# A change to a kernel

A Trainium2 kernel in raw Bass. Each change is traced through the code before it is run; then its result is given, and at the end why.

## The inputs

The reference program's inputs, by name, type and shape:

~~~text
L0_attn_x: float32 [2, 1024, 512]
L0_attn_log_decay: float32 [16]
L0_attn_Wq: float32 [512, 512]
L0_attn_Wk: float32 [512, 512]
L0_attn_Wv: float32 [512, 512]
L0_attn_Wo: float32 [512, 512]
L0_attn_Wg1: float32 [512, 32]
L0_attn_Wg2: float32 [32, 512]
L0_attn_norm_w: float32 [512]
L0_ffn_W1: float32 [2048, 512]
L0_ffn_W2: float32 [512, 2048]
L0_ffn_W3: float32 [2048, 512]
L1_attn_z: float32 [4, 512, 512]
L1_attn_W_bc: float32 [128, 512]
L1_attn_W_dt: float32 [512, 64]
L1_attn_b_dt: float32 [512]
L1_attn_A_log: float32 [512, 32]
L1_attn_D_param: float32 [512]
L1_ffn_w_gate_up: float32 [4096, 512]
L1_ffn_w_down: float32 [512, 2048]
~~~

## The kernel

This version passes the check below. Parts that the changes do not touch are left out, as marked.

~~~python
from contextlib import ExitStack
import concourse.bass as bass
from concourse import mybir
F32 = mybir.dt.float32
F32R = mybir.dt.float32r
BF16 = mybir.dt.bfloat16
ALU = mybir.AluOpType
ACT = mybir.ActivationFunctionType
P = 128
D = 512
KD = D // P
BATCH, SEQ = 2, 1024
TOK = BATCH * SEQ
TT = 512
NT = TOK // TT
TILES_PER_SEQ = SEQ // TT
HID = 2048
NH, HD = 16, 32
HPT = P // HD
CH = 128
CPT = TT // CH
NS = 32
RK = 64
# ... lines 24 to 27 left out
C_ID, C_MEAN, C_HEAD, C_HAD, C_DIFF, C_MASK, C_POS, C_BD = (i * P for i in range(8))
C_REV = 8 * P
C_M1, C_M2, C_EPS = C_REV + 1, C_REV + 2, C_REV + 3
# ... lines 31 to 33 left out
class Prog:
    def __init__(self, nc, ctx):
        self.nc, self.ctx = nc, ctx
    def sb(self, name, shape, dt=F32):
        return self.ctx.enter_context(self.nc.sbuf_tensor(name, shape, dt))
    def ps(self, name, shape, dt=F32):
        return self.ctx.enter_context(self.nc.psum_tensor(name, shape, dt))
    def sem(self, name):
        return self.nc.alloc_semaphore(name)
# ... lines 43 to 46 left out
def hadamard_phase(nc, const, w2n, aw_hi, aw_lo, w2h, cn, aw, x_dram, x, s_x):
    NC = HID // P
    STAGES = NC.bit_length() - 1
# ... lines 50 to 62 left out
        last = bufs[STAGES % 2]
# ... lines 64 to 66 left out
            def _(sp):
                sp.dma_start(a[:, :, :], w2n).then_inc(s_w2, 16)
                sp.dma_start(const[:, :], cn).then_inc(s_const, 16)
                for t in range(NT):
                    sp.dma_start(x[:, :, t * TT:(t + 1) * TT], x_dram[:, :, t * TT:(t + 1) * TT]).then_inc(s_x[t], 16)
                for i in range(4):
                    sp.wait_ge(s_lo, i)
                    sp.dma_start(aw_raw[:, 0], aw[i]).then_inc(s_aw, 16)
                for c in range(0, NC, 4):
                    sp.wait_ge(s_ev, c + 4)
                    sp.dma_start(w2h[:, c:c + 4, :], other[:, c:c + 4, :]).then_inc(s_out, 16)
                sp.wait_ge(s_out, 16 * (NC // 4))
            @block.vector
            def _(dve):
                dve.wait_ge(s_w2, 16)
                for s in range(STAGES):
                    h = 1 << s
                    src = bufs[s % 2][:, :, :].rearrange("p (g two h) d -> p g two (h d)", two=2, h=h)
                    dst = bufs[(s + 1) % 2][:, :, :].rearrange("p (g two h) d -> p g two (h d)", two=2, h=h)
                    if s:
                        dve.wait_ge(s_stage, 2 * s)
                    dve.tensor_tensor(dst[:, :, 0], src[:, :, 0], src[:, :, 1], ALU.add).then_inc(s_stage, 1)
                    dve.tensor_tensor(dst[:, :, 1], src[:, :, 0], src[:, :, 1], ALU.subtract).then_inc(s_stage, 1)
            @block.tensor
            def _(pe):
                pe.wait_ge(s_stage, 2 * STAGES)
                pe.wait_ge(s_const, 16)
                for c in range(NC):
                    if c >= 4:
                        pe.wait_ge(s_ev, c - 3)
                    pe.matmul(acc[:, c % 4], const[:, C_HAD:C_HAD + P], last[:, c, :]).then_inc(s_mm, 1)
            @block.scalar
            def _(act):
                for i in range(4):
                    act.wait_ge(s_aw, 16 * (i + 1))
                    act.copy(aw_hi[:, i], aw_raw[:, 0]).then_inc(s_hi, 1)
                for c in range(NC):
                    act.wait_ge(s_mm, c + 1)
                    act.mul(other[:, c, :], acc[:, c % 4], float(HID) ** -0.5).then_inc(s_ev, 1)
            @block.gpsimd
            def _(pool):
                for i in range(4):
                    pool.wait_ge(s_hi, i + 1)
                    pool.tensor_tensor(aw_lo[:, i], aw_raw[:, 0], aw_hi[:, i].bitcast(F32), ALU.subtract)\
                        .then_inc(s_lo, 1)
def attention_phase(nc, const, x, s_x, aw_hi, aw_lo, ld_tok, ld_feat, ld_cols, wg1_d, wg2_d, nw_d):
    with ExitStack() as ctx:
# ... lines 114 to 133 left out
        st = p.sb("state", [P, KD, CH])
# ... lines 135 to 144 left out
        s_dexp, s_dm = p.sem("decay_exp"), p.sem("decay_masked")
        s_xh, s_xl = p.sem("attn_xh"), p.sem("attn_xl")
        s_pj = p.sem("proj_done")
        s_at, s_dt = p.sem("proj_taken_by_act"), p.sem("proj_taken_by_dve")
# ... lines 149 to 161 left out
        TPS = TILES_PER_SEQ
# ... lines 163 to 166 left out
        with nc.Block() as block:
            @block.sync
            def _(sp):
                sp.dma_start(ldt, ld_tok).then_inc(s_sm, 16)
                sp.dma_start(ldf, ld_feat).then_inc(s_sm, 16)
                sp.dma_start(nw, nw_d).then_inc(s_sm, 16)
                sp.dma_start(kdec[:, :], ld_cols).then_inc(s_sm, 16)
                sp.dma_start(wg1[:, :, :], wg1_d).then_inc(s_sm, 16)
                sp.dma_start(wg2[:, :], wg2_d).then_inc(s_sm, 16)
            @block.tensor
            def _(pe):
                pe.wait_ge(s_sm, 96)
                def tile(b, u):
# ... lines 180 to 186 left out
                    def project(name, w, m):
                        out = bank(at[name] + m)
                        for k in range(KD):
                            mm = three_passes(pe, out, aw_hi[:, w, k, m * P:(m + 1) * P],
                                              aw_lo[:, w, k, m * P:(m + 1) * P],
                                              xh[:, k, :], xl[:, k, :], k == 0, k == KD - 1)
                        mm.then_inc(s_pj, 1)
# ... lines 194 to 198 left out
                    for c in range(CPT):
                        out = bank(at["v"] + c)
                        cs = slice(c * CH, (c + 1) * CH)
                        for k in range(KD):
                            mm = three_passes(pe, out, xh[:, k, cs], xl[:, k, cs],
# ... lines 204 to 206 left out
                    for k in range(KD):
                        mm = pe.matmul(g1_ps, wg1[:, k, :], x[:, k, bass.ts(t, TT)],
# ... lines 209 to 215 left out
                    for c in range(CPT):
                        out = bank(at["kT"] + c)
                        for m in range(KD):
                            mm = pe.transpose(out[:, m * P:(m + 1) * P], kT[:, m, c * CH:(c + 1) * CH],
                                              const[:, C_ID:C_ID + P])
                        mm.then_inc(s_pj, 1)
                    for c in range(CPT):
                        n = CPT * t + c
                        cs = slice(c * CH, (c + 1) * CH)
                        for j in range(HPT):
                            r = slice(j * HD, (j + 1) * HD)
                            pe.wait_ge(s_pr, HPT * n)
                            for m in range(KD):
                                mm = pe.matmul(scores[:, j, m, :], kT[r, m, cs], qT[r, m, cs])
# ... lines 230 to 238 left out
                        for m in range(KD):
                            mm = pe.matmul(u_ps[:, m, :], kd[:, c, m * P:(m + 1) * P], v[:, c, m * P:(m + 1) * P])
                        mm.then_inc(s_u, 1)
                        for j in range(HPT):
                            pe.wait_ge(s_pr, HPT * n + j + 1)
                            for m in range(KD):
                                h = m * HPT + j
                                mm = pe.matmul(o_ps[j * HD:(j + 1) * HD, m, :], v[:, c, h * HD:(h + 1) * HD],
# ... lines 247 to 260 left out
            def _(act):
                act.wait_ge(s_sm, 96)
                for j in range(HPT):
                    for m in range(KD):
                        h = m * HPT + j
                        act.activation(dmask[:, j, m, :], const[:, C_DIFF:C_DIFF + P], ACT.Exp,
                                       scale=ldt[:, h:h + 1]).then_inc(s_dexp, 1)
                for m in range(KD):
                    act.activation(qdec[:, m, :], const[:, C_POS:C_POS + P], ACT.Exp,
                                   scale=ldf[:, m:m + 1]).then_inc(s_dexp, 1)
                act.activation(kdec[:, :], kdec[:, :], ACT.Exp,
                               scale=const[:, C_REV:C_REV + 1]).then_inc(s_dexp, 1)
# ... lines 273 to 275 left out
                with act.Fori(0, NT) as t:
# ... lines 277 to 291 left out
                    for m in range(KD):
# ... lines 293 to 295 left out
                        act.activation(sd[:, m % 2], proj[:, (at["norm"] + m) % 2], ACT.Sqrt,
                                       bias=const[:, C_EPS:C_EPS + 1]).then_inc(s_at, 1)
# ... lines 298 to 300 left out
            def _(dve):
# ... lines 302 to 358 left out
                with dve.Fori(0, BATCH) as b:
                    dve.wait_ge(s_st, (SEQ // CH + 1) * b)
                    dve.memset(st[:, :, :], 0.0).then_inc(s_st, 1)
                    with dve.Fori(0, TPS) as u:
                        tile(b, u)
def layernorm_phase(nc, const, tag, x, xh=None, xl=None, out=None):
    with ExitStack() as ctx:
# ... lines 366 to 371 left out
        s_m, s_c, s_q, s_v, s_s, s_r, s_x, s_h, s_l, s_o = (p.sem(f"{tag}_{n}") for n in (
            "mean", "centred", "squares", "var", "sd", "rstd", "x", "hi", "lo", "stored"))
        with nc.Block() as block:
            def tiles(eng, stages):
                with eng.Fori(0, NT // 2) as i:
                    for stage in stages:
                        for s in range(2):
                            stage(2 * i + s, s, 2 * i)
            @block.tensor
            def _(pe):
                def means(t, s, done):
                    pe.wait_ge(s_c, done)
                    for k in range(KD):
                        mm = pe.matmul(mean[:, s], const[:, C_MEAN:C_MEAN + P], x[:, k, bass.ts(t, TT)],
                                       start=(k == 0), stop=(k == KD - 1))
                    mm.then_inc(s_m, 1)
                def variances(t, s, done):
                    pe.wait_ge(s_q, t + 1)
                    pe.wait_ge(s_s, done)
                    for k in range(KD):
                        mm = pe.matmul(var[:, s], const[:, C_MEAN:C_MEAN + P], sq[:, s, k, :],
                                       start=(k == 0), stop=(k == KD - 1))
                    mm.then_inc(s_v, 1)
                tiles(pe, [means, variances])
            @block.vector
            def _(dve):
                def centre(t, s, done):
                    dve.wait_ge(s_m, t + 1)
                    dve.wait_ge(s_x, done)
                    dve.wait_ge(s_q, done)
                    dve.tensor_tensor(xc[:, s], x[:, :, bass.ts(t, TT)],
                                      mean[:, s].unsqueeze(1).to_broadcast([P, KD, TT]),
                                      ALU.subtract).then_inc(s_c, 1)
                def scale(t, s, done):
                    dve.wait_ge(s_s, t + 1)
                    dve.reciprocal(sd[:, s], sd[:, s]).then_inc(s_r, 1)
                    dve.wait_ge(s_r, t + 1)
                    dve.tensor_tensor(x[:, :, bass.ts(t, TT)], xc[:, s],
                                      sd[:, s].unsqueeze(1).to_broadcast([P, KD, TT]), ALU.mult).then_inc(s_x, 1)
                tiles(dve, [centre, scale])
            @block.scalar
            def _(act):
                def square(t, s, done):
                    act.wait_ge(s_c, t + 1)
                    act.wait_ge(s_v, done)
                    act.activation(sq[:, s], xc[:, s], ACT.Square).then_inc(s_q, 1)
                def root(t, s, done):
                    act.wait_ge(s_v, t + 1)
                    act.wait_ge(s_x, done)
                    act.activation(sd[:, s], var[:, s], ACT.Sqrt, bias=const[:, C_EPS:C_EPS + 1]).then_inc(s_s, 1)
                def high(t, s, done):
                    act.wait_ge(s_x, t + 1)
                    act.copy(xh[:, :, bass.ts(t, TT)], x[:, :, bass.ts(t, TT)]).then_inc(s_h, 1)
                tiles(act, [square, root] + ([high] if xh is not None else []))
            if xh is not None:
                @block.gpsimd
                def _(pool):
                    with pool.Fori(0, NT) as t:
                        pool.wait_ge(s_h, t + 1)
                        pool.tensor_tensor(xl[:, :, bass.ts(t, TT)], x[:, :, bass.ts(t, TT)],
                                           xh[:, :, bass.ts(t, TT)].bitcast(F32), ALU.subtract).then_inc(s_l, 1)
            if out is not None:
                @block.sync
                def _(sp):
                    with sp.Fori(0, NT) as t:
                        sp.wait_ge(s_x, t + 1)
                        sp.dma_start(out[:, :, bass.ts(t, TT)], x[:, :, bass.ts(t, TT)]).then_inc(s_o, 16)
                    sp.wait_ge(s_o, 16 * NT)
def ffn_phase(nc, tag, x, xh, xl, w13_d, w2_d):
    with ExitStack() as ctx:
# ... lines 442 to 455 left out
        s_raw, s_wh, s_wl = (p.sem(f"{tag}_{n}") for n in ("w_in", "w_hi", "w_lo"))
        s_gu, s_s, s_h, s_hh, s_hl, s_y, s_add = (p.sem(f"{tag}_{n}") for n in (
            "gate_up_done", "silu_done", "h_done", "h_hi", "h_lo", "y_done", "y_added"))
        NQ = NT * HC
        with nc.Block() as block:
            @block.sync
            def _(sp):
                with sp.Fori(0, NG) as g:
                    sp.wait_ge(s_wl, 2 * g)
                    sp.dma_start(raw13[:, :, :, :].rearrange("p a k n -> p (a k n)"), w13_d[:, g, :]).then_inc(s_raw, 16)
                    sp.dma_start(raw2[:, :, :].rearrange("p c d -> p (c d)"), w2_d[:, g, :]).then_inc(s_raw, 16)
            @block.gpsimd
            def _(pool):
                with pool.Fori(0, NG // 2) as gp:
                    for slot in range(2):
                        g = gp * 2 + slot
                        pool.wait_ge(s_wh, 2 * g + 2)
                        pool.tensor_tensor(w13l[:, slot], raw13[:, :, :, :], w13h[:, slot].bitcast(F32),
                                           ALU.subtract).then_inc(s_wl, 1)
                        pool.tensor_tensor(w2l[:, slot], raw2[:, :, :], w2h[:, slot].bitcast(F32),
                                           ALU.subtract).then_inc(s_wl, 1)
            @block.tensor
            def _(pe):
                def gate_up(g, t, c, slot):
                    q = (g * NT + t) * HC + c
                    pe.wait_ge(s_h, q + 1)
                    for a, out in ((0, gate), (1, up)):
                        for k in range(KD):
                            cs = slice(c * P, (c + 1) * P)
                            mm = three_passes(pe, out[:, c], w13h[:, slot, a, k, cs], w13l[:, slot, a, k, cs],
                                              xh[:, k, bass.ts(t, TT)], xl[:, k, bass.ts(t, TT)],
                                              k == 0, k == KD - 1)
                    mm.then_inc(s_gu, 1)
                def down(g, t, c, slot):
                    q = (g * NT + t) * HC + c
                    pe.wait_ge(s_hl, q + 1)
                    if c == 0:
                        pe.wait_ge(s_add, g * NT + t)
                    for m in range(KD):
                        ms = slice(m * P, (m + 1) * P)
                        mm = three_passes(pe, y[:, m], w2h[:, slot, c, ms], w2l[:, slot, c, ms],
                                          hh[:, c], hl[:, c], c == 0, c == HC - 1)
                    mm.then_inc(s_y, 1)
                def tile(g, t, slot, before):
                    gate_up(g, t, 0, slot)
                    if before is not None:
                        down(*before)
                    gate_up(g, t, 1, slot)
                    down(g, t, 0, slot)
# ... lines 505 to 517 left out
            def _(act):
                def split(g, slot):
                    act.wait_ge(s_raw, 32 * g + 32)
                    act.wait_ge(s_y, HC + NQ * (g - 1) if not isinstance(g, int) or g else 0)
                    act.copy(w13h[:, slot], raw13[:, :, :, :]).then_inc(s_wh, 1)
                    act.copy(w2h[:, slot], raw2[:, :, :]).then_inc(s_wh, 1)
                def tile(g, t):
                    for c in range(HC):
                        q = (g * NT + t) * HC + c
                        act.wait_ge(s_gu, q + 1)
                        act.wait_ge(s_h, q + 1)
                        act.activation(sg[:, c], gate[:, c], ACT.Silu).then_inc(s_s, 1)
                        act.wait_ge(s_h, q + HC + 1)
                        act.wait_ge(s_y, q + 1)
                        act.copy(hh[:, c], h[:, c]).then_inc(s_hh, 1)
# ... lines 533 to 540 left out
                split(0, 0)
                with act.Fori(0, NG // 2 - 1) as gp:
                    groups(gp, False)
                groups(NG // 2 - 1, True)
            @block.vector
            def _(dve):
                dve.sem_inc(s_h, HC)
                dve.sem_inc(s_y, HC)
                def hidden(g, t, c):
                    q = (g * NT + t) * HC + c
                    dve.wait_ge(s_s, q + 1)
                    dve.tensor_tensor(h[:, c], sg[:, c], up[:, c], ALU.mult).then_inc(s_h, 1)
                    dve.wait_ge(s_h, q + HC + 1)
                    dve.wait_ge(s_hh, q + 1)
                    dve.wait_ge(s_y, q + 1)
                    dve.tensor_tensor(hl[:, c], h[:, c], hh[:, c].bitcast(F32), ALU.subtract).then_inc(s_hl, 1)
                def add(g, t):
                    dve.wait_ge(s_y, HC + (g * NT + t + 1) * HC)
                    dve.tensor_tensor(x[:, :, bass.ts(t, TT)], x[:, :, bass.ts(t, TT)], y[:, :, :],
                                      ALU.add).then_inc(s_add, 1)
                def tile(g, t, before):
                    hidden(g, t, 0)
                    if before is not None:
                        dve.wait_ge(s_add, before[0] * NT + before[1])
                        add(*before)
                    hidden(g, t, 1)
                def groups(gp, first):
                    for slot in range(2):
                        g = gp * 2 + slot
                        tile(g, 0, None if first and slot == 0 else (g - 1, NT - 1))
                        with dve.Fori(1, NT) as t:
                            tile(g, t, (g, t - 1))
                groups(0, True)
# ... lines 574 to 790 stand in the diff
    s_x = [nc.alloc_semaphore(f"x_in{t}") for t in range(NT)]
    with ExitStack() as ctx:
        p = Prog(nc, ctx)
        const = p.sb("const", [P, CW])
        x = p.sb("x", [P, KD, TOK])
        with ExitStack() as attn:
            q = Prog(nc, attn)
            aw_hi = q.sb("attn_w_hi_sb", [P, 4, KD, D], F32R)
            aw_lo = q.sb("attn_w_lo_sb", [P, 4, KD, D], F32R)
            hadamard_phase(nc, const, w2n, aw_hi, aw_lo, w2h, cn, aw, x_d, x, s_x)
            attention_phase(nc, const, x, s_x, aw_hi, aw_lo, ld_tok, ld_feat, ld_cols, wg1_d, wg2_d, nw_d)
        with ExitStack() as parts:
            q = Prog(nc, parts)
            xh, xl = q.sb("x_hi0", [P, KD, TOK], F32R), q.sb("x_lo0", [P, KD, TOK], F32R)
# ... lines 805 to 811 stand in the diff
            layernorm_phase(nc, const, "ln2", x, xh, xl)
            ffn_phase(nc, "ffn1", x, xh, xl, w13b, w2b)
        layernorm_phase(nc, const, "ln3", x, out=out)
def kernel(**inputs):
    import ml_dtypes
    import numpy as np
    import concourse.bacc as bacc
    from concourse.bass_utils import run_bass_kernel_spmd
    def rows(w):
        return np.ascontiguousarray(w.reshape(w.shape[0] // P, P, w.shape[1]).transpose(1, 0, 2))
    def grouped(w1t, w3t):
        both = np.stack([rows(w1t), rows(w3t)], axis=1).reshape(P, 2, KD, NG, GW)
        return np.ascontiguousarray(both.transpose(0, 3, 1, 2, 4)).reshape(P, NG, 2 * KD * GW)
    n = {k: np.asarray(v) for k, v in inputs.items()}
    f = np.float32
    i = np.arange(P)
    const = np.zeros((P, CW), f)
    const[:, C_ID:C_ID + P] = np.eye(P)
    const[:, C_MEAN:C_MEAN + P] = 1.0 / D
    const[:, C_HEAD:C_HEAD + P] = (i[:, None] // HD == i[None] // HD) / HD
    had = np.ones((1, 1))
    while len(had) < P:
        had = np.block([[had, had], [had, -had]])
    const[:, C_HAD:C_HAD + P] = had
    const[:, C_DIFF:C_DIFF + P] = np.maximum(i[None] - i[:, None], 0)
# ... lines 837 to 840 left out
    const[:, C_M1] = -(i >= NS).astype(f)
    const[:, C_M2] = -(i >= 2 * NS).astype(f)
    const[:, C_EPS] = EPS
    sel = np.zeros((3 * NS, NS, P), ml_dtypes.bfloat16)
    for s in range(NS):
        sel[s::NS, s] = 1
    ld = n["L0_attn_log_decay"]
    wbc = n["L1_attn_W_bc"].T
    wb, wc = wbc[:, RK:RK + NS], wbc[:, RK + NS:]
    arrays = {
        "x_t": rows(n["L0_attn_x"].reshape(TOK, D).T),
        "const": const,
        "w2a_t": rows(n["L0_ffn_W2"].T),
        "attn_w": np.stack([rows(n[f"L0_attn_{w}"]) for w in ("Wq", "Wk", "Wv", "Wo")]),
        "ld_tok": np.ascontiguousarray(np.broadcast_to(ld, (P, NH))),
        "ld_feat": np.ascontiguousarray(np.repeat(ld, HD).reshape(KD, P).T),
        "ld_cols": np.ascontiguousarray(np.broadcast_to(np.repeat(ld, HD), (P, D))),
        "wg1": rows(n["L0_attn_Wg1"]),
        "wg2": np.ascontiguousarray(n["L0_attn_Wg2"]),
# ... lines 860 to 866 stand in the diff
        "w13b": grouped(n["L1_ffn_w_gate_up"][:HID].T, n["L1_ffn_w_gate_up"][HID:].T),
        "w2b": rows(n["L1_ffn_w_down"].T).reshape(P, NG, HC * D),
    }
    nc = bacc.Bacc("TRN2", target_bir_lowering=False, num_devices=1)
    args = [nc.dram_tensor(f"in_{k}", a.shape, mybir.dt.from_np(a.dtype), kind="ExternalInput").ap()
            for k, a in arrays.items()]
    out = nc.dram_tensor("out_t", (P, KD, TOK), F32, kind="ExternalOutput").ap()
    program(nc, *args, out)
    r = run_bass_kernel_spmd(nc, [{f"in_{k}": a for k, a in arrays.items()}], core_ids=[0])
    got = r.results[0]["out_t"]
    return np.ascontiguousarray(got.transpose(2, 1, 0)).reshape(BATCH, SEQ, D)
~~~

## The check

Each version is built for the chip and then run in the instruction-level simulator with its race detector on. The run must end, and the outputs must be finite and agree with the reference within bounds. A version can fail by a data race, a semaphore race, a deadlock, NaN or inf, wrong values, a read of memory that it has not written, or a refusal by the build. The simulator fills memory that was never written with NaN and refuses most reads of bytes that still belong to an earlier tile. The race detector takes semaphore waits and drains, with what follows from them, as order. Queue order serves between TensorE's matmuls and transposes, except in the row-tile case below; on another engine it does not order a compute instruction's write after an earlier compute instruction's read, whatever the distance. It also counts as data races, when nothing orders them, two engines on one PSUM bank and 32-partition quadrant, reads included; two matmuls from different row tiles of one tiling mode into one bank and quadrant; and two Pool instructions in which different Q7 cores both read or both write the same 16 partitions, the cores being counted from each operand's start partition. A wait on an engine's compute instruction covers its earlier compute instructions. Most reads of SBUF or PSUM bytes last written under another tensor's name are refused, padding included.

## Change 1, to the kernel above

~~~diff
--- before.py
+++ after.py
@@ -574,217 +574,285 @@
                 with dve.Fori(1, NG // 2) as gp:
                     groups(gp, False)
                 add(NG - 1, NT - 1)
-def scan_phase(nc, const, x, sel_d, wbc_d, wdt_d, fp_d):
-    HALVES, HF = 2, KD // 2
+def scan_prepare_phase(nc, const, x, sel, feat, a, delta, du, parts, sel_d, wbc_d, wdt_d, fp_d):
     with ExitStack() as ctx:
         p = Prog(nc, ctx)
-        sel = p.sb("selectors", [3 * NS, NS, P], BF16)
-        wbc = p.sb("w_bc", [P, KD, RK + 6 * NS])
+        bdt = feat[:, 0:KD]
+        wbc = p.sb("w_bc", [P, KD, 2, P])
         wdt = p.sb("w_dt", [RK, D])
-        feat = p.sb("scan_feat", [P, 2 * KD])
-        bdt, dpar = feat[:, 0:KD], feat[:, KD:2 * KD]
-        a = p.sb("a_neg", [P, KD, NS])
-        rank = p.sb("rank", [RK, TT])
-        soft = p.sb("soft", [P, KD, TT])
-        delta = p.sb("delta", [P, KD, TT])
-        du = p.sb("du", [P, KD, TT])
-        bc_hi = p.sb("bc_hi", [3 * NS, 2, TT], BF16)
-        bc_r = p.sb("bc_rest", [3 * NS, 2, TT])
-        parts = p.sb("bc_parts", [3 * NS, 2, TT], BF16)
-        bs = p.sb("b_spread", [P, 2, TT])
-        db = p.sb("d_b", [P, 2, HF, TT])
-        hs = p.sb("h_states", [P, 2, HF, TT])
-        hc = p.sb("h_times_c", [P, 2, HF, TT])
-        hlast = p.sb("h_last", [P, KD, NS])
-        tmp = p.sb("y_tmp", [P, TT])
-        b_ps = p.ps("b_ps", [P, 2, TT])
-        c_ps = p.ps("c_ps", [P, 2, TT])
-        da = p.ps("decay", [P, HF, TT])
-        y = p.ps("scan_y", [P, HF, TT])
-        names = ("in", "a", "rank_mm", "rank", "bc_mm", "split", "dt_mm", "abs", "relu", "soft", "delta", "du",
-                 "b_mm", "c_mm", "b_spread", "decay", "db", "h", "hlast", "hc", "ysum", "ytmp", "yout", "zero")
-        (s_in, s_a, s_rm, s_r, s_bm, s_sp, s_dm, s_ab, s_re, s_so, s_de, s_du, s_b, s_c, s_bs, s_da, s_db,
-         s_h, s_hl, s_hc, s_y, s_yt, s_yo, s_z) = (p.sem(f"scan_{n}") for n in names)
-        STEPS = HALVES * NS
-        TPS = TILES_PER_SEQ
-        SPLIT = 5
-        def steps(eng, t, body, after_half=None):
-            for half in range(HALVES):
-                for n in range(2):
-                    body(STEPS * t + NS * half + n, n, half, n, n == 0)
-                with eng.Fori(1, NS // 2) as i:
-                    for u in range(2):
-                        body(STEPS * t + NS * half + 2 * i + u, u, half, 2 * i + u, False)
-                if after_half:
-                    after_half(half)
+        rank = p.sb("rank", [RK, 2, TT])
+        soft = p.sb("soft", [P, 2, KD, TT])
+        bc_hi = p.sb("bc_hi", [3 * NS, 2, 2, TT], BF16)
+        bc_r = p.sb("bc_rest", [3 * NS, 2, 2, TT])
+        bc = p.ps("bc_rank", [P, 2, 2, TT])
+        dt = p.ps("dt", [P, KD, TT])
+        s_in, s_a, s_bc, s_r, s_dt, s_ab, s_re, s_so, s_de, s_du, s_sp, s_pt = (p.sem(f"prep_{n}") for n in (
+            "in", "a", "bc_mm", "rank", "dt_mm", "abs", "relu", "soft", "delta", "du", "split", "parts"))
+        RH = RK // 2
+        def tiles(eng, stages):
+            with eng.Fori(0, NT // 2) as i:
+                for stage in stages:
+                    for s in range(2):
+                        stage(2 * i + s, s, 2 * i)
         with nc.Block() as block:
             @block.sync
             def _(sp):
-                sp.dma_start(sel[:, :, :], sel_d).then_inc(s_in, 16)
-                sp.dma_start(wbc[:, :, :], wbc_d).then_inc(s_in, 16)
+                sp.dma_start(wbc[:, :, :, :], wbc_d).then_inc(s_in, 16)
                 sp.dma_start(wdt[:, :], wdt_d).then_inc(s_in, 16)
                 sp.dma_start(feat[:, :], fp_d[:, 0:2 * KD]).then_inc(s_in, 16)
                 sp.dma_start(a[:, :, :], fp_d[:, 2 * KD:].rearrange("p (k n) -> p k n", k=KD)).then_inc(s_in, 16)
+                sp.dma_start(sel[:, :, :], sel_d).then_inc(s_in, 16)
+                sp.wait_ge(s_in, 80)
             @block.tensor
             def _(pe):
                 pe.wait_ge(s_in, 80)
-                with pe.Fori(0, NT) as t:
-                    pe.wait_ge(s_yo, HF * HALVES * t)
-                    for k in range(KD):
-                        mm = pe.matmul(y[0:RK, 0], wbc[:, k, 0:RK], x[:, k, bass.ts(t, TT)],
-                                       start=(k == 0), stop=(k == KD - 1))
-                    mm.then_inc(s_rm, 1)
-                    pe.wait_ge(s_h, HF * STEPS * t + HF)
+                def project(t, s, done):
+                    pe.wait_ge(s_r, 2 * done)
+                    pe.wait_ge(s_sp, 2 * done)
                     for i in range(2):
                         for k in range(KD):
-                            cs = slice(RK + 3 * NS * i, RK + 3 * NS * (i + 1))
-                            mm = pe.matmul(da[0:3 * NS, i], wbc[:, k, cs], x[:, k, bass.ts(t, TT)],
+                            mm = pe.matmul(bc[:, s, i], wbc[:, k, i, :], x[:, k, bass.ts(t, TT)],
                                            start=(k == 0), stop=(k == KD - 1))
-                        mm.then_inc(s_bm, 1)
-                    pe.wait_ge(s_r, t + 1)
-                    for m in range(KD):
-                        if m < 2:
-                            pe.wait_ge(s_r, t + 1)
-                        else:
-                            pe.wait_ge(s_re, KD * t + m - 1)
-                        pe.matmul(y[:, m % 2], wdt[:, m * P:(m + 1) * P], rank[:, :]).then_inc(s_dm, 1)
-                    def sum_states(s, slot, start):
-                        pe.wait_ge(s_hc, s + 3)
-                        for f in range(HF):
-                            mm = pe.matmul(y[:, f], const[:, C_ID:C_ID + P], hc[:, slot, f, :],
-                                           start=start, stop=True, skip_group_check=True)
-                        mm.then_inc(s_y, 1)
-                    def body(s, slot, half, n, first):
-                        pe.wait_ge(s_bs, s + 1)
-                        if first:
-                            pe.wait_ge(s_sp, SPLIT * t + SPLIT)
-                        pe.matmul(b_ps[:, slot], sel[:, n, :], parts[:, 0, :]).then_inc(s_b, 1)
-                        pe.wait_ge(s_hc, s + 1)
-                        pe.matmul(c_ps[:, slot], sel[:, n, :], parts[:, 1, :]).then_inc(s_c, 1)
-                        if first:
-                            return
-                        if isinstance(n, int) and n == 1:
-                            if half == 0:
-                                pe.wait_ge(s_re, KD * t + KD)
-                            pe.wait_ge(s_yo, HF * (HALVES * t + half))
-                        sum_states(s - 1, 1 - slot, isinstance(n, int) and n == 1)
-                    def tail(half):
-                        sum_states(STEPS * t + NS * (half + 1) - 1, 1, False)
-                    steps(pe, t, body, tail)
+                        mm.then_inc(s_bc, 1)
+                def step_size(t, s, done):
+                    pe.wait_ge(s_r, 2 * t + 2)
+                    for m in range(KD):
+                        pe.wait_ge(s_re, KD * done + (m + 1 if s else 0))
+                        pe.matmul(dt[:, m], wdt[:, m * P:(m + 1) * P], rank[:, s]).then_inc(s_dt, 1)
+                tiles(pe, [project, step_size])
             @block.scalar
             def _(act):
                 act.wait_ge(s_in, 80)
                 act.activation(a[:, :, :], a[:, :, :], ACT.Exp).then_inc(s_a, 1)
                 act.wait_ge(s_a, 1)
                 act.mul(a[:, :, :], a[:, :, :], -1.0).then_inc(s_a, 1)
+                def ranks(t, s, done):
+                    act.wait_ge(s_bc, 2 * t + 2)
+                    act.wait_ge(s_dt, KD * done)
+                    for i in range(2):
+                        act.copy(rank[i * RH:(i + 1) * RH, s], bc[P - RH:P, s, i]).then_inc(s_r, 1)
+                def magnitude(t, s, done):
+                    act.wait_ge(s_de, done)
+                    for m in range(KD):
+                        act.wait_ge(s_dt, KD * t + m + 1)
+                        act.activation(soft[:, s, m, :], dt[:, m], ACT.Abs, bias=bdt[:, m:m + 1]).then_inc(s_ab, 1)
+                def exponent(t, s, done):
+                    act.wait_ge(s_ab, KD * t + KD)
+                    act.activation(soft[:, s], soft[:, s], ACT.Exp, scale=-1.0).then_inc(s_so, 1)
+                def logarithm(t, s, done):
+                    act.wait_ge(s_so, 2 * done + s + 1)
+                    act.activation(soft[:, s], soft[:, s], ACT.Ln, bias=1.0).then_inc(s_so, 1)
+                tiles(act, [ranks, magnitude, exponent, logarithm])
                 act.wait_ge(s_a, 2)
-                with act.Fori(0, NT) as t:
-                    act.wait_ge(s_rm, t + 1)
-                    act.copy(rank[:, :], y[0:RK, 0]).then_inc(s_r, 1)
-                    act.wait_ge(s_de, t)
-                    for m in range(KD):
-                        act.wait_ge(s_dm, KD * t + m + 1)
-                        act.activation(soft[:, m, :], y[:, m % 2], ACT.Abs, bias=bdt[:, m:m + 1]).then_inc(s_ab, 1)
-                    act.wait_ge(s_ab, KD * t + KD)
-                    act.activation(soft[:, :, :], soft[:, :, :], ACT.Exp, scale=-1.0).then_inc(s_so, 1)
-                    act.wait_ge(s_so, 2 * t + 1)
-                    act.activation(soft[:, :, :], soft[:, :, :], ACT.Ln, bias=1.0).then_inc(s_so, 1)
-                    act.wait_ge(s_du, t + 1)
-                    act.wait_ge(s_sp, SPLIT * t + SPLIT)
-                    def body(s, slot, half, n, first):
-                        act.wait_ge(s_b, s + 1)
-                        act.wait_ge(s_db, s + 1)
-                        act.copy(bs[:, slot], b_ps[:, slot]).then_inc(s_bs, 1)
-                        for f in range(HF):
-                            act.wait_ge(s_h, HF * s + f + 1)
-                            act.activation(da[:, f], delta[:, HF * half + f, :], ACT.Exp,
-                                           scale=a[:, HF * half + f, bass.ds(n, 1)]).then_inc(s_da, 1)
-                        act.wait_ge(s_h, HF * s + 2 * HF)
-                        act.copy(hlast[:, HF * half:HF * (half + 1), bass.ds(n, 1)],
-                                 hs[:, slot, :, TT - 1:TT]).then_inc(s_hl, 1)
-                    steps(act, t, body)
+            @block.vector
+            def _(dve):
+                dve.memset(parts[:, :, NT * TT:], 0.0).then_inc(s_pt, 1)
+                def first(t, s, done):
+                    dve.wait_ge(s_r, 2 * t + 2)
+                    dve.wait_ge(s_pt, done + 1)
+                    dve.tensor_copy(bc_hi[:, s], bc[0:3 * NS, s]).then_inc(s_sp, 1)
+                def first_rest(t, s, done):
+                    dve.wait_ge(s_sp, 2 * done + s + 1)
+                    dve.scalar_tensor_tensor(out=bc_r[:, s], in0=bc_hi[:, s], scalar=const[0:3 * NS, C_M1:C_M1 + 1],
+                                             in1=bc[0:3 * NS, s], op0=ALU.mult, op1=ALU.add).then_inc(s_sp, 1)
+                def second(t, s, done):
+                    dve.wait_ge(s_sp, 2 * done + s + 3)
+                    dve.tensor_copy(bc_hi[:, s], bc_r[:, s]).then_inc(s_mid, 1)
+                def second_rest(t, s, done):
+                    dve.wait_ge(s_mid, t + 1)
+                    dve.scalar_tensor_tensor(out=bc_r[:, s], in0=bc_hi[:, s], scalar=const[0:3 * NS, C_M2:C_M2 + 1],
+                                             in1=bc_r[:, s], op0=ALU.mult, op1=ALU.add).then_inc(s_rest, 1)
+                def third(t, s, done):
+                    dve.wait_ge(s_rest, t + 1)
+                    dve.tensor_copy(parts[:, :, bass.ts(t, TT)], bc_r[:, s]).then_inc(s_pt, 1)
+                def positive(t, s, done):
+                    for m in range(KD):
+                        dve.wait_ge(s_ab, KD * t + m + 1)
+                        dve.tensor_scalar(delta[:, m, bass.ts(t, TT)], dt[:, m], bdt[:, m:m + 1], 0.0,
+                                          ALU.add, ALU.max).then_inc(s_re, 1)
+                def softplus(t, s, done):
+                    dve.wait_ge(s_re, KD * t + KD)
+                    dve.wait_ge(s_so, 2 * done + s + 3)
+                    dve.tensor_tensor(delta[:, :, bass.ts(t, TT)], delta[:, :, bass.ts(t, TT)], soft[:, s],
+                                      ALU.add).then_inc(s_de, 1)
+                s_mid, s_rest = p.sem("prep_mid"), p.sem("prep_rest")
+                tiles(dve, [first, first_rest, second, second_rest, positive, third, softplus])
             @block.gpsimd
             def _(pool):
-                pool.sem_inc(s_bs, 2)
-                pool.sem_inc(s_db, 2)
                 with pool.Fori(0, NT) as t:
-                    pool.wait_ge(s_du, t + 1)
-                    def body(s, slot, half, n, first):
-                        pool.wait_ge(s_bs, s + 3)
-                        pool.wait_ge(s_hl, s + 1)
-                        pool.tensor_tensor(db[:, slot], du[:, HF * half:HF * (half + 1), :],
-                                           bs[:, slot].unsqueeze(1).to_broadcast([P, HF, TT]),
-                                           ALU.mult).then_inc(s_db, 1)
-                    steps(pool, t, body)
+                    pool.wait_ge(s_de, t + 1)
+                    pool.tensor_tensor(du[:, :, bass.ts(t, TT)], delta[:, :, bass.ts(t, TT)],
+                                       x[:, :, bass.ts(t, TT)], ALU.mult).then_inc(s_du, 1)
+def scan_phase(nc, const, x, sel, feat, a, delta, du, parts):
+    HF = KD // 2
+    SEGS = TILES_PER_SEQ * 2
+    Q = 4
+    with ExitStack() as ctx:
+        p = Prog(nc, ctx)
+        dpar = feat[:, KD:2 * KD]
+        bs = p.sb("b_spread", [P, Q, TT])
+        db = p.sb("d_b", [P, Q, HF, TT])
+        hs = p.sb("h_states", [P, 2, HF, TT])
+        hc = p.sb("h_times_c", [P, 2, HF, TT])
+        hlast = p.sb("h_last", [P, KD, NS])
+        tmp = p.sb("y_tmp", [P, HF, TT])
+        b_ps = p.ps("b_ps", [P, 2, TT])
+        c_ps = p.ps("c_ps", [P, 2, TT])
+        da = p.ps("decay", [P, HF, TT])
+        y = p.ps("scan_y", [P, HF, TT])
+        names = ("b_mm", "c_mm", "b_spread", "decay", "db", "h", "hlast", "hc", "ysum", "ytmp", "yout", "zero",
+                 "go_act", "go_pool")
+        s_b, s_c, s_bs, s_da, s_db, s_h, s_hl, s_hc, s_y, s_yt, s_yo, s_z, s_ga, s_gp = (p.sem(f"scan_{n}") for n in names)
+        C_BS, C_DB, C_H, C_HL, C_HC = 2, Q, Q * HF, 2, 2
+        class Step:
+            def __init__(self, b, seg, n, known):
+                self.b, self.seg, self.n, self.known = b, seg, n, known
+                self.s = SEGS * NS * b + NS * seg + n
+                self.half = seg % 2
+                self.t = TILES_PER_SEQ * b + seg // 2
+            def after(self, k):
+                if self.known and self.n + k >= NS:
+                    return Step(self.b, self.seg + 1, self.n + k - NS, True)
+                return Step(self.b, self.seg, self.n + k, self.known)
+        def steps(eng, b, seg, body):
+            def some(i, known):
+                for u in range(Q):
+                    body(Step(b, seg, Q * i + u, known), u)
+            some(0, True)
+            with eng.Fori(1, NS // Q - 1) as i:
+                some(i, False)
+            some(NS // Q - 1, True)
+        with nc.Block() as block:
+            @block.tensor
+            def _(pe):
+                def spread_b(st, u):
+                    pe.wait_ge(s_bs, st.s - 2 + 1 + C_BS)
+                    pe.matmul(b_ps[:, u % 2], sel[:, st.n, :], parts[:, 0, bass.ts(st.t, TT)]).then_inc(s_b, 1)
+                def spread_c(st, u):
+                    pe.wait_ge(s_hc, st.s - 2 + 1 + C_HC)
+                    pe.matmul(c_ps[:, u % 2], sel[:, st.n, :], parts[:, 1, bass.ts(st.t, TT)]).then_inc(s_c, 1)
+                def sum_states(s, u, start):
+                    pe.wait_ge(s_hc, s + 1 + C_HC)
+                    for f in range(HF):
+                        mm = pe.matmul(y[:, f], const[:, C_ID:C_ID + P], hc[:, u % 2, f, :],
+                                       start=start, stop=True, skip_group_check=True)
+                    mm.then_inc(s_y, 1)
+                def body(st, u):
+                    if not (st.known and st.n == 0):
+                        start = st.known and st.n == 1
+                        if start:
+                            pe.wait_ge(s_yo, HF * (SEGS * st.b + st.seg))
+                        sum_states(st.s - 1, u - 1, start)
+                    spread_c(st.after(1), u + 1)
+                    spread_b(st.after(Q), u)
+                zero = Step(0, 0, 0, True)
+                spread_c(zero, 0)
+                for k in range(Q):
+                    spread_b(zero.after(k), k)
+                with pe.Fori(0, BATCH) as b:
+                    for seg in range(SEGS):
+                        steps(pe, b, seg, body)
+                        sum_states(SEGS * NS * b + NS * (seg + 1) - 1, 1, False)
+            @block.scalar
+            def _(act):
+                def take_b(st, u):
+                    act.wait_ge(s_b, st.s + 1)
+                    act.wait_ge(s_db, st.s - Q + 1 + C_DB)
+                    act.copy(bs[:, u % Q], b_ps[:, u % 2]).then_inc(s_bs, 1)
+                def decays(st, f):
+                    m = HF * st.half + f
+                    act.wait_ge(s_h, HF * (st.s - 1) + f + 1 + C_H)
+                    if st.known:
+                        act.sem_inc(s_ga, 1)
+                    act.activation(da[:, f], delta[:, m, bass.ts(st.t, TT)], ACT.Exp,
+                                   scale=a[:, m, bass.ds(st.n, 1)]).then_inc(s_da, 1)
+                def keep(s, u, half, n):
+                    act.wait_ge(s_h, HF * s + HF + C_H)
+                    act.copy(hlast[:, HF * half:HF * (half + 1), bass.ds(n, 1)],
+                             hs[:, u % 2, :, TT - 1:TT]).then_inc(s_hl, 1)
+                def body(st, u):
+                    decays(st, 0)
+                    take_b(st.after(2), u + 2)
+                    decays(st, 1)
+                    if not (st.known and st.n == 0):
+                        keep(st.s - 1, u - 1, st.half, st.n - 1)
+                zero = Step(0, 0, 0, True)
+                for k in range(2):
+                    take_b(zero.after(k), k)
+                with act.Fori(0, BATCH) as b:
+                    for seg in range(SEGS):
+                        steps(act, b, seg, body)
+                        keep(SEGS * NS * b + NS * (seg + 1) - 1, 1, seg % 2, NS - 1)
+            @block.gpsimd
+            def _(pool):
+                pool.sem_inc(s_bs, C_BS)
+                pool.sem_inc(s_db, C_DB)
+                def body(st, u):
+                    pool.wait_ge(s_bs, st.s + 1 + C_BS)
+                    pool.wait_ge(s_h, HF * (st.s - Q + 1) + C_H)
+                    pool.sem_inc(s_gp, 1)
+                    pool.tensor_tensor(db[:, u], du[:, HF * st.half:HF * (st.half + 1), bass.ts(st.t, TT)],
+                                       bs[:, u].unsqueeze(1).to_broadcast([P, HF, TT]),
+                                       ALU.mult).then_inc(s_db, 1)
+                with pool.Fori(0, BATCH) as b:
+                    for seg in range(SEGS):
+                        steps(pool, b, seg, body)
             @block.vector
             def _(dve):
-                dve.sem_inc(s_hl, 2)
-                dve.sem_inc(s_hc, 2)
-                dve.sem_inc(s_h, HF)
-                def tile(b, u):
-                    t = b * TPS + u
-                    dve.wait_ge(s_bm, 2 * t + 2)
-                    dve.wait_ge(s_y, STEPS * t)
-                    src = da[0:3 * NS, :, :]
-                    dve.tensor_copy(bc_hi[:, :, :], src).then_inc(s_sp, 1)
-                    dve.wait_ge(s_sp, SPLIT * t + 1)
-                    dve.scalar_tensor_tensor(out=bc_r[:, :, :], in0=bc_hi[:, :, :], scalar=const[0:3 * NS, C_M1:C_M1 + 1],
-                                             in1=src, op0=ALU.mult, op1=ALU.add).then_inc(s_sp, 1)
-                    dve.wait_ge(s_sp, SPLIT * t + 2)
-                    dve.tensor_copy(bc_hi[:, :, :], bc_r[:, :, :]).then_inc(s_sp, 1)
-                    dve.wait_ge(s_sp, SPLIT * t + 3)
-                    dve.scalar_tensor_tensor(out=bc_r[:, :, :], in0=bc_hi[:, :, :], scalar=const[0:3 * NS, C_M2:C_M2 + 1],
-                                             in1=bc_r[:, :, :], op0=ALU.mult, op1=ALU.add).then_inc(s_sp, 1)
-                    dve.wait_ge(s_sp, SPLIT * t + 4)
-                    dve.tensor_copy(parts[:, :, :], bc_r[:, :, :]).then_inc(s_sp, 1)
-                    dve.wait_ge(s_da, HF * STEPS * t)
-                    for m in range(KD):
-                        dve.wait_ge(s_ab, KD * t + m + 1)
-                        dve.tensor_scalar(delta[:, m, :], y[:, m % 2], bdt[:, m:m + 1], 0.0, ALU.add, ALU.max)\
-                           .then_inc(s_re, 1)
-                    dve.wait_ge(s_re, KD * t + KD)
-                    dve.wait_ge(s_so, 2 * t + 2)
-                    dve.tensor_tensor(delta[:, :, :], delta[:, :, :], soft[:, :, :], ALU.add).then_inc(s_de, 1)
-                    dve.wait_ge(s_de, t + 1)
-                    dve.wait_ge(s_db, STEPS * t)
-                    dve.tensor_tensor(du[:, :, :], delta[:, :, :], x[:, :, bass.ts(t, TT)], ALU.mult).then_inc(s_du, 1)
+                dve.sem_inc(s_hl, C_HL)
+                dve.sem_inc(s_hc, C_HC)
+                dve.sem_inc(s_h, C_H)
+                def scan(st, u, f):
+                    m = HF * st.half + f
+                    dve.wait_ge(s_da, HF * st.s + f + 1)
+                    dve.tensor_tensor_scan(hs[:, u % 2, f, :], da[:, f], db[:, u, f, :],
+                                           hlast[:, m, bass.ds(st.n, 1)], ALU.mult, ALU.add).then_inc(s_h, 1)
+                def times_c(s, u):
+                    dve.wait_ge(s_h, HF * s + HF + C_H)
+                    dve.wait_ge(s_c, s + 1)
+                    dve.tensor_tensor(hc[:, u % 2], hs[:, u % 2],
+                                      c_ps[:, u % 2].unsqueeze(1).to_broadcast([P, HF, TT]),
+                                      ALU.mult).then_inc(s_hc, 1)
+                def leave(b, seg):
+                    done = SEGS * b + seg
+                    dve.wait_ge(s_y, NS * (done + 1))
+                    for f in range(HF):
+                        m = HF * (seg % 2) + f
+                        xt = x[:, m, bass.ts(TILES_PER_SEQ * b + seg // 2, TT)]
+                        dve.wait_ge(s_yo, HF * done)
+                        dve.scalar_tensor_tensor(out=tmp[:, f], in0=xt, scalar=dpar[:, m:m + 1], in1=y[:, f],
+                                                 op0=ALU.mult, op1=ALU.add).then_inc(s_yt, 1)
+                    for f in range(HF):
+                        m = HF * (seg % 2) + f
+                        xt = x[:, m, bass.ts(TILES_PER_SEQ * b + seg // 2, TT)]
+                        dve.wait_ge(s_yt, HF * done + f + 1)
+                        dve.tensor_tensor(xt, xt, tmp[:, f], ALU.add).then_inc(s_yo, 1)
+                def body(st, u):
+                    dve.wait_ge(s_db, st.s + 1 + C_DB)
+                    dve.wait_ge(s_hl, st.s - 1 + C_HL)
+                    dve.wait_ge(s_hc, st.s - 1 + C_HC)
+                    scan(st, u, 0)
+                    if not (st.known and st.n == 0):
+                        if not (st.known and st.n == 1 and st.seg == 0):
+                            dve.wait_ge(s_y, st.s - 2)
+                        else:
+                            dve.wait_ge(s_y, SEGS * NS * st.b)
+                        times_c(st.s - 1, u - 1)
+                    scan(st, u, 1)
+                    if st.known and st.n == 1 and st.seg > 0:
+                        leave(st.b, st.seg - 1)
+                with dve.Fori(0, BATCH) as b:
+                    dve.wait_ge(s_hl, SEGS * NS * b + C_HL)
+                    dve.memset(hlast[:, :, :], 0.0).then_inc(s_z, 1)
                     dve.wait_ge(s_z, b + 1)
-                    dve.wait_ge(s_hl, STEPS * t + 2)
-                    def body(s, slot, half, n, first):
-                        dve.wait_ge(s_db, s + 3)
-                        dve.wait_ge(s_hl, s + 1)
-                        dve.wait_ge(s_hc, s + 1)
-                        for f in range(HF):
-                            m = HF * half + f
-                            dve.wait_ge(s_da, HF * s + f + 1)
-                            dve.tensor_tensor_scan(hs[:, slot, f, :], da[:, f], db[:, slot, f, :],
-                                                   hlast[:, m, bass.ds(n, 1)], ALU.mult, ALU.add).then_inc(s_h, 1)
-                        dve.wait_ge(s_h, HF * s + 2 * HF)
-                        dve.wait_ge(s_c, s + 1)
-                        if first:
-                            dve.wait_ge(s_y, s)
-                        else:
-                            dve.wait_ge(s_y, s - 1)
-                        dve.tensor_tensor(hc[:, slot], hs[:, slot],
-                                          c_ps[:, slot].unsqueeze(1).to_broadcast([P, HF, TT]),
-                                          ALU.mult).then_inc(s_hc, 1)
-                    def leave(half):
-                        dve.wait_ge(s_y, STEPS * t + NS * (half + 1))
-                        for f in range(HF):
-                            m = HF * half + f
-                            i = (HALVES * t + half) * HF + f
-                            xt = x[:, m, bass.ts(t, TT)]
-                            dve.wait_ge(s_yo, i)
-                            dve.scalar_tensor_tensor(out=tmp[:, :], in0=xt, scalar=dpar[:, m:m + 1], in1=y[:, f],
-                                                     op0=ALU.mult, op1=ALU.add).then_inc(s_yt, 1)
-                            dve.wait_ge(s_yt, i + 1)
-                            dve.tensor_tensor(xt, xt, tmp[:, :], ALU.add).then_inc(s_yo, 1)
-                    steps(dve, t, body, leave)
-                with dve.Fori(0, BATCH) as b:
-                    dve.wait_ge(s_hl, STEPS * TPS * b + 2)
-                    dve.memset(hlast[:, :, :], 0.0).then_inc(s_z, 1)
-                    with dve.Fori(0, TPS) as u:
-                        tile(b, u)
+                    for seg in range(SEGS):
+                        if seg >= 2:
+                            dve.wait_ge(s_hl, SEGS * NS * b + NS * (seg - 1) + C_HL)
+                        steps(dve, b, seg, body)
+                        last = SEGS * NS * b + NS * (seg + 1) - 1
+                        dve.wait_ge(s_y, last - 1)
+                        times_c(last, 1)
+                    leave(b, SEGS - 1)
 def program(nc, x_d, cn, w2n, aw, ld_tok, ld_feat, ld_cols, wg1_d, wg2_d, nw_d, w13a, sel_d, wbc_d, wdt_d,
             fp_d, w13b, w2b, out):
     w2h = nc.dram_tensor("w2_hadamard", (P, HID // P, D), F32, kind="Internal").ap()
@@ -805,7 +873,15 @@
             layernorm_phase(nc, const, "ln0", x, xh, xl)
             ffn_phase(nc, "ffn0", x, xh, xl, w13a, w2h.rearrange("p (g c) d -> p g (c d)", g=NG))
         layernorm_phase(nc, const, "ln1", x)
-        scan_phase(nc, const, x, sel_d, wbc_d, wdt_d, fp_d)
+        with ExitStack() as scan:
+            q = Prog(nc, scan)
+            sel = q.sb("selectors", [3 * NS, NS, P], BF16)
+            feat = q.sb("scan_feat", [P, 2 * KD])
+            a = q.sb("a_neg", [P, KD, NS])
+            delta, du = q.sb("delta", [P, KD, TOK]), q.sb("delta_x", [P, KD, TOK])
+            bc_parts = q.sb("bc_parts", [3 * NS, 2, TOK + TT], BF16)
+            scan_prepare_phase(nc, const, x, sel, feat, a, delta, du, bc_parts, sel_d, wbc_d, wdt_d, fp_d)
+            scan_phase(nc, const, x, sel, feat, a, delta, du, bc_parts)
         with ExitStack() as parts:
             q = Prog(nc, parts)
             xh, xl = q.sb("x_hi1", [P, KD, TOK], F32R), q.sb("x_lo1", [P, KD, TOK], F32R)
@@ -860,7 +936,8 @@
         "norm_w": np.ascontiguousarray(n["L0_attn_norm_w"].reshape(KD, P).T),
         "w13a": grouped(n["L0_ffn_W1"].T, n["L0_ffn_W3"].T),
         "selectors": sel,
-        "wbc": rows(np.concatenate([wbc[:, :RK], wb, wb, wb, wc, wc, wc], axis=1)),
+        "wbc": rows(np.concatenate([wb, wb, wb, wbc[:, :RK // 2], wc, wc, wc, wbc[:, RK // 2:RK]], axis=1))
+        .reshape(P, KD, 2, P),
         "wdt": np.ascontiguousarray(n["L1_attn_W_dt"].T),
         "scan_feat": np.concatenate([n["L1_attn_b_dt"].reshape(KD, P).T, n["L1_attn_D_param"].reshape(KD, P).T,
                                      rows(n["L1_attn_A_log"]).reshape(P, KD * NS)], axis=1),
~~~

### Trace

1. The hunks in order.
- Hunk 1 replaces `scan_phase` with two functions.
  - `scan_prepare_phase` uses PSUM `bc` [P,2,2,TT] and `dt` [P,KD,TT]; SBUF `rank`, `soft`, `bc_hi`, `bc_r`; 12 semaphores plus `s_mid` and `s_rest`.
  - `scan_phase` uses PSUM `b_ps`, `c_ps`, `da`, `y`; rings `bs` and `db` of Q=4; `hs` and `hc` of 2; `hlast`; `tmp`; 14 semaphores.
- Hunk 2 allocates `sel`, `feat`, `a`, `delta`, `du` and `bc_parts` [96,2,TOK+TT] around both.
- Hunk 3 reorders `wbc` into (P,KD,2,P).

2. Space. `bc` takes 4 banks and `dt` 4; the scan takes 2+2+2+2. Both make 8, and each slice of TT fp32 is exactly one bank. SBUF during the scan is about 4 (const) + 32 (x) + 8 + 64 + 10 + 45 KiB, far below 208.

3. Weights. Columns are wb three times (96), 32 rank columns, wc three times, then the other 32. So `bc[:, s, 0]` holds B on partitions 0-95 and rank 0-31 on 96-127, and `bc[:, s, 1]` holds C and rank 32-63. `act.copy(rank[i * RH:(i + 1) * RH, s], bc[P - RH:P, s, i])` fills `rank` in that order, matching `wdt`.

4. `bc` reuse. ACT reads quadrant 3 and DVE quadrants 0-2, and DVE's `first` waits `s_r` 2t+2 besides, which transitively covers the matmuls. For i=1 (done=2) `project` waits `s_r` 4 and `s_sp` 4. `first` and `first_rest` give two increments per tile, and `second` onward no longer reads `bc`. The reuse is ordered.

5. The split chain, done=0. `first` makes `s_sp` 1, 2; `first_rest` waits 1, 2 and makes 3, 4; `second` waits 3, 4; then `s_mid` t+1 and `s_rest` t+1 follow. Next trip, `first` waits `s_pt` 3, which is the memset plus thirds 0 and 1, so `bc_hi` and `bc_r` are free. Masks M1 and M2 give hi, rest and rest of rest on the three groups, as intended.

6. `dt` reuse. For tile 1, m=0, `pe.wait_ge(s_re, KD * done + (m + 1 if s else 0))` asks for 1: `positive` of tile 0, m=0, which itself waited `s_ab` 1. Both readers are therefore done. For tile 2 it asks 8, all earlier reads. Could PE, ACT and DVE stall in a ring? Tile 1's matmul needs `positive` 0, which needs `magnitude` 0, which is ahead of `magnitude` 1 on ACT; no cycle. `soft` is guarded by `s_de` done, and `s_so` runs 1, 2 (Exp), then 3, 4 (Ln), met by `softplus` at 3 and 4. `rank` is guarded by `s_dt` KD*done.

7. Loads. Five DMAs make 80, and `sp.wait_ge(s_in, 80)` makes `sel` land in this phase. DVE reads `bdt` only after `s_ab`, whose producer waited 80.

8. Scan indices. Each segment has 32 steps: i=0, a loop 1..6, i=7. In the loop n is at most 27, so `after(4)` reaches 31 without crossing. At i=7 the crossing is known and moves to seg+1. For b=0, seg=3 that gives t=2, the next batch's tile. For b=1 it gives t=4, elements 2048-2559 of `bc_parts`; are these written? `dve.memset(parts[:, :, NT * TT:], 0.0)` writes them on all 96 partitions under that name.

9. Ring for B. `spread_b` of step s waits `s_bs` s+1.
- Steps 0 and 1 pass on the primed 2; step 2 waits 3, take 0, which is the slot's former content.
- `take_b` of s waits `s_db` s+1: step 4 needs 5, that is db 0, the former reader of `bs` slot 0.
- Pool at step 4 waits `s_bs` 7 (take 4) and `s_h` 2*1+8=10, scan step 0 complete, so `db` slot 0 is free.

10. Decay and states. `decays(s, f)` waits 2(s-1)+f+1+8, exactly scan (s-1, f); at s=0 the thresholds 7 and 8 are met by the priming. Separate banks keep `da[:, 0]` and `da[:, 1]` apart. Before writing `hs` slot s%2, DVE waits `s_hl` s+1 and `s_hc` s+1: keep and product of s-2 are done. `keep(s-1)` may now overlap scan s, but it reads the other `hs` slot and writes column n-1 of `hlast` while the scan reads column n.

11. Products. In body s, `times_c(s-1)` needs `s_h` 2s+8, `s_c` s and `s_y` s-2, i.e. the sum of s-3, the former reader of that `hc` slot. At n=1, seg=0 it waits 128b instead of 128b-1: for b=1, 128 needs the final sum of batch 0, already waited by `leave`. Indices u-1=-1 give slot 1, correct for n=4i-1. `spread_c(s+1)` waits `s_hc` s+2, product s-1 done; bank reuse is closed.

12. A cycle between the four engines? PE body s waits product s-1, which sits after scan (s,0) on DVE. That scan needs db s from `spread_b(s)` in PE body s-4, and da (s,0) from ACT, whose preceding `take_b(s+1)` needs PE body s-3. The product needs `spread_c(s-1)` from PE body s-2. Every dependency lies earlier. The end extras also finish: take 257 waits `s_db` 258, db 253.

13. Segment edge, b=0, seg=1. PE body n=0 skips the sum; body n=1 waits `s_yo` 2. DVE body n=1 runs scan, product 32, scan, then `leave(0, 0)`, which waits `s_y` 32, already issued by the closing `sum_states(31, 1, False)`. Product 32 needs only `s_y` 31. So `leave` is reachable and `y` restarts only afterwards. In `leave`, `tmp` is guarded by `s_yo` HF*done and the in-place add by `s_yt`.

14. Batch edge and carry. The memset waits `s_hl` 130 at b=1, all 128 keeps, and `s_z` orders the scans after it. Seg 2 waits `s_hl` 34 for the first segment's keeps, so half 0 carries into the second tile.

15. Priming. Pool primes `s_bs`, and ACT increments it only after `s_b`, whose matmul saw the priming. `s_hl` gains ACT increments only after a DVE scan that follows DVE's priming. `s_ga` and `s_gp` are never waited on, so their increments cannot satisfy a wrong wait. No final wait value is negative: for instance, the smallest for `s_hc` is 1, for `s_h` on Pool 2 and for `s_y` 0.

16. Operands. Pool touches only SBUF, always from partition 0. `du`'s multiply reads `bs` from SBUF; `times_c` and `leave` each have one PSUM input, within the VectorE limit on PSUM inputs that the Trainium skill gives in "PSUM — Partial Sum Buffer". How the phase boundary drains is not printed in the change.

17. Weighing: no fault was found. The riskiest new access is the read of `bc_parts` past TOK by the run-ahead spreads, closed by `dve.memset(parts[:, :, NT * TT:], 0.0)`. Next comes the restart of `y`, closed by `pe.wait_ge(s_yo, HF * (SEGS * st.b + st.seg))`. The forecast is a pass, with remaining doubt on how the builder treats the register expressions and the bare increments.

Verdict before the run: it passes the check (chance of passing: 84 in 100).

### Result

The version passed the check.

## Why change 1 passed

A near version deadlocked:

~~~text
DeadlockException: Deadlock detected!
simulate(): machine quiescent with 10 timeline(s) still parked — deadlock:
  Core 0: PE waits for DVE, DVE waits for ACT, ACT waits for PE.
  The program has branches, so an instruction said to be still to come may never run.
  Core 0: PE is stuck at I-3269 (Matmult, kernel.py:621): prep_relu (Sem174) is 4 and must be >= 5. DVE I-3423 (TensorScalarPtr, kernel.py:671) adds 1 on each pass of its loop, and DVE is stuck in that loop at I-10239; 7 more instructions would add to it.
[cut]
~~~

From that version to this one:

~~~diff
--- before.py
+++ after.py
@@ -618,5 +618,5 @@
                     pe.wait_ge(s_r, 2 * t + 2)
                     for m in range(KD):
-                        pe.wait_ge(s_re, KD * t + m + 1 if s else KD * t + m)
+                        pe.wait_ge(s_re, KD * done + (m + 1 if s else 0))
                         pe.matmul(dt[:, m], wdt[:, m * P:(m + 1) * P], rank[:, s]).then_inc(s_dt, 1)
                 tiles(pe, [project, step_size])
~~~

The place that could most easily have broken is the reuse of the four `dt` banks in `scan_prepare_phase`. Both tiles of a trip issue their `step_size` matmuls into the same `dt[:, m]`. Tile 1 must therefore wait for tile 0's readers, but for nothing that depends on tile 1 itself.

`pe.wait_ge(s_re, KD * done + (m + 1 if s else 0))` does this. With `done` 0, s 1 and m 0 it asks for 1, which is `positive` of tile 0, m 0. That instruction waited for `s_ab` 1, so ACT's `magnitude` read is covered too. With s 0 in the next trip it asks for 8, all earlier reads.

The near version used `KD * t + m + 1` when s is 1. For t 1 and m 0 that is 5, and the message shows `prep_relu` at 4 needing 5. The four increments come from tile 0. The fifth is tile 1's own `positive`, which waits for `s_ab` 5. Tile 1's `magnitude` posts that after `s_dt` 5, and the blocked matmul is what would post it. This is the message's ring of PE, DVE and ACT.

The rule comes from the code and the message: a reuse wait may count only increments that can arrive before the waiting instruction.

On a chip. No chip run of this version is shown, and a pass in the simulator leaves that open.

The trace in hindsight. The forecast was right. Step 6 decided it. It took tile 1, m=0, found a threshold of 1, tied it to `positive` of tile 0 and asked whether PE, ACT and DVE could form a ring, which is the ring the near version met. Recounted, its values 1 and 8 hold, as do 10 in step 9, 258 in step 12, and 130 and 34 in step 14. The pass settles, for the simulator, the doubt of step 17 about register expressions and bare increments, and that of step 16 about the unprinted drain at the phase boundary.

To carry over. When a loop is regrouped so that two tiles share PSUM banks within one trip, put the second tile's number into each reuse wait and check that the threshold counts the previous tile's readers, not increments that the waiting matmul must itself enable.
